# A change to a kernel

A Trainium2 kernel in raw Bass. Each change is traced through the code before it is run; then its result is given, and at the end why.

## The inputs

From the reference program:

~~~python
kernel_name = 'mk_xattn_ffn_d1_seqx_r4_e16d03'
~~~

The reference program's inputs, by name, type and shape:

~~~text
x: float32 [4, 512, 512]
ctx_2048: float32 [4, 512, 512]
L0_ffn_w_router: float32 [512, 128]
L0_ffn_w_gate: float32 [512, 2048]
L0_ffn_w_up: float32 [512, 2048]
L0_ffn_w_down: float32 [256, 512]
L0_ffn_amplitudes: float32 [128, 8, 2]
L0_ffn_expert_scale: float32 [128]
L0_ffn_shared_w_gate: float32 [512, 512]
L0_ffn_shared_w_up: float32 [512, 512]
L0_ffn_shared_w_down: float32 [512, 512]
~~~

## The kernel

This version passes the check below. Parts that the changes do not touch are left out, as marked.

~~~python
from contextlib import ExitStack
import concourse.bass as bass
from concourse import mybir
ALU = mybir.AluOpType
ACT = mybir.ActivationFunctionType
AX = mybir.AxisListType
F32 = mybir.dt.float32
F16 = mybir.dt.float16
BF16 = mybir.dt.bfloat16
U32 = mybir.dt.uint32
I32 = mybir.dt.int32
ABSMAX = bass.bass_isa.ReduceOp.absmax
# ... lines 13 to 24 left out
class Chain:
    def __init__(self, eng, sem, per_tile, t):
        self.eng, self.sem, self.per_tile, self.base, self.n = eng, sem, per_tile, per_tile * t, 0
# ... lines 28 to 30 left out
    def sync(self, back=0):
        self.eng.wait_ge(self.sem, self.base + (self.n - back))
    def end(self):
        assert self.n == self.per_tile, (self.n, self.per_tile)
def settle(eng, passed):
    eng.sem_inc(passed, 1)
def wait_at(eng, sem, value):
    if value > 0:
        eng.wait_ge(sem, value)
def build(nc, x, ctx, w_router, w_gate, w_up, w_down, amplitudes, expert_scale,
          s_gate, s_up, s_down, out):
    B, S, D = x.shape
    E = w_router.shape[1]
    I = w_down.shape[0]
    K = w_gate.shape[1] // I
    TOPK = 4
    KC = D // P
    NB = S // P
    TILES = B * NB
    CW = 512
    KPC = CW // I
    PAIRS = K // KPC
    IS = s_gate.shape[1]
    HW = I + IS
# ... lines 55 to 61 stand in the diff
        return max([m for m in range(1, n) if SLOT[m] == SLOT[n]], default=None)
    def slot_uses(n):
        return len([m for m in range(1, n + 1) if SLOT[m] == SLOT[n]])
    x_t = x.rearrange("b s d -> (b s) d")
    ctx_t = ctx.rearrange("b s d -> (b s) d")
    out_t = out.rearrange("b s d -> (b s) d")
    with ExitStack() as stack:
# ... lines 69 to 73 left out
        wgu = [sb(f"gate_up_{h}", [P, 2 * (PAIRS + 1), KC, CW], F16) for h in ("hi", "lo")]
# ... lines 75 to 77 left out
        w_back = sb("w_back", [P, CHUNKS])
# ... lines 79 to 139 left out
        before = sb("before", [P, E])
        picked = sb("picked", [P, E])
        weight = sb("weight", [P, E])
        weight_sum = sb("weight_sum", [P, 1])
        denom = sb("denom", [P, 1])
        inv_denom = sb("inv_denom", [P, 1])
        weightT = sb("weightT", [P, P])
        coef = sb("coef", [P, 2, K])
        silu = sb("silu", [P, 2, CW])
        part = sb("part", [P, 2, CW])
        hid = sb("hid", [P, 2, HW])
# ... lines 151 to 164 left out
        up_ps = [bank("up0"), bank("up1")]
        turn_ps = [bank("turn0"), bank("turn1")]
        even_ps, odd_ps = bank("even"), bank("odd")
        turned = [t[:].bitcast(F16) for t in turn_ps]
        SIDE = HW // 2
# ... lines 170 to 179 left out
        w_summed, w_lane, w_hi_done, w_ready = sem("w_summed"), sem("w_lane"), sem("w_hi_done"), sem("w_ready")
# ... lines 181 to 184 left out
        turned0, kept0, turned1, kept1 = sem("turned0"), sem("kept0"), sem("turned1"), sem("kept1")
# ... lines 186 to 194 left out
        coef_full, coef_done = sem("coef_full"), sem("coef_done")
        gate_full, up_full, silu_done = sem("gate_full"), sem("up_full"), sem("silu_done")
        up_read, mix_acc = sem("up_read"), sem("mix_acc")
        hid_step, h_hi_done = sem("hid_step"), sem("h_hi_done")
        out_scaled = sem("out_scaled")
        down_full, down_read = sem("down_full"), sem("down_read")
# ... lines 201 to 236 stand in the diff
            if n == 0:
                return wr[h][:].rearrange("p c w -> p (c w)")
            if n == DOWN:
                return wd[h][:].rearrange("p c w -> p (c w)")
            return wgu[h][:, n - 1].rearrange("p c w -> p (c w)")
        def w_staged(n):
            width = KC * E if n == 0 else HC * D if n == DOWN else KC * CW
            return y_out[:, 1, :] if n == 0 else stage[SLOT[n]][:, 0:width]
        def wait_scale(eng, n):
            group = [first <= n < end for first, end in GROUPS].index(True)
            eng.wait_ge(w_lane, W_LANE * (group + 1))
        def wait_ready(eng, n):
            eng.wait_ge(w_ready, n + 1)
        def wait_staged(eng, n):
            if n == 0:
                eng.wait_ge(router_in, 16)
            else:
                eng.wait_ge(stage_in[SLOT[n]], 16 * slot_uses(n) + (16 if n == DOWN else 0))
        def wait_ctx_rounded(eng, c):
            if c in (2, 3):
                eng.wait_ge(ctx_round_dve, CTX_ROUNDS * (c - 1))
            else:
                eng.wait_ge(ctx_round_pool, CTX_ROUNDS * (c + 1 if c < 2 else c - 1))
        block = stack.enter_context(nc.Block())
        @block.sync
        def _(sp):
# ... lines 263 to 271 left out
            def load_chunk(n):
# ... lines 273 to 282 left out
                def put(dst0, src):
                    kc = src.shape[0] // P
# ... lines 285 to 324 left out
            sp.wait_ge(stored[0], 16 * (TILES // 2))
            sp.wait_ge(stored[1], 16 * (TILES // 2))
        @block.gpsimd
        def _(pool):
# ... lines 329 to 336 left out
            def scale_ctx(c):
                pool.wait_ge(ctx_lane, CTX_LANE * (c // NB + 1))
                k = c % NB
                c4 = lambda a: a.rearrange("p (c n) -> p c n", c=KC)
                nc.gpsimd.tensor_tensor(c4(ctx_in[:, k]), c4(ctx_in[:, k]),
                                        ctx_mul[:, k].unsqueeze(2).to_broadcast([P, KC, P]), ALU.mult
                                        ).then_inc(ctx_scaled_pool, 1)
            def round_ctx(c):
# ... lines 345 to 349 left out
                if c >= 2:
                    pool.wait_ge(turned0, turn_of(HI, "ctx", c - 2) + 1)
                ch.did(nc.gpsimd.tensor_tensor(ctx_q[:, k % 2], ctx_in[:, k], ctx_m[:, k % 2], ALU.subtract))
                ch.end()
            def rstd_of(t):
                pool.wait_ge(stat_step, STAT_STEPS * (t + 1))
                nc.gpsimd.tensor_tensor(rstd[:], var[:], minus_half[:], ALU.pow).then_inc(rstd_done, 1)
            def round_x(t):
# ... lines 358 to 361 left out
                if t >= 1:
                    pool.wait_ge(turned1, turn_of(LO, "x", t - 1) + 1)
                ch.did(nc.gpsimd.tensor_tensor(x_q[:], x_v[:], x_m[:], ALU.subtract))
                ch.end()
            def rstd2_of(t):
                ch = Chain(pool, rstd2_done, RSTD_STEPS, t)
                pool.wait_ge(ln_step, LN_STEPS * t + 4)
                ch.did(nc.gpsimd.tensor_tensor(gain2[:], var2[:], minus_half[:], ALU.pow))
                ch.sync()
                ch.did(nc.gpsimd.tensor_tensor(shift2[:], neg_mean2[:], gain2[:], ALU.mult))
# ... lines 372 to 380 stand in the diff
                    return
                pool.wait_ge(mix_acc, done)
                nc.gpsimd.tensor_tensor(mixed, mixed, one, ALU.add).then_inc(mix_acc, 1)
                pool.wait_ge(mix_acc, done + 1)
                nc.gpsimd.tensor_tensor(mixed, mixed, two, ALU.add).then_inc(mix_acc, 1)
            pool.wait_ge(made, 6)
            rstd_of(0)
            round_ctx(0)
            round_ctx(1)
            round_x(0)
# ... lines 391 to 420 stand in the diff
            def sum_w(n):
                wait_staged(act, n)
                nc.scalar.activation(w_part(0, n).bitcast(BF16), w_staged(n), ACT.Abs,
                                     accum_out=w_max[:, n:n + 1]).then_inc(w_summed, 1)
            def scale_ctx(k):
                act.wait_ge(ctx_lane, CTX_LANE)
                for kc in range(KC):
                    part_k = ctx_in[:, k, kc * P:(kc + 1) * P]
                    ins = nc.scalar.activation(part_k, part_k, ACT.Copy, scale=ctx_mul[:, k, kc:kc + 1])
                ins.then_inc(ctx_scaled_act, 1)
            def split_w(n):
                wait_scale(act, n)
                nc.scalar.activation(w_part(0, n), w_staged(n), ACT.Copy, scale=w_scale[:, n:n + 1]
                                     ).then_inc(w_hi_done, 1)
            def keep_ctx(c):
                b, k = c // NB, c % NB
                act.wait_ge(turned0, turn_of(HI, "ctx", c) + 1)
                if c == NB:
                    wait_ready(act, DOWN)
                nc.scalar.copy(ctx_qT[:, b, :, k * P:(k + 1) * P],
                               turned[0].bitcast(BF16)[:, 0:KC * P].rearrange("p (c n) -> p c n", c=KC)
                               ).then_inc(kept0, 1)
            def norm1(t):
                act.wait_ge(rstd_done, t + 1)
                wait_at(act, xq_step, XQ_STEPS * (t - 1) + 5)
                nc.scalar.activation(y[:], x_in[:, t % 2, :], ACT.Identity, bias=neg_mean[:]).then_inc(y_done, 1)
                act.wait_ge(y_done, 2 * t + 1)
                nc.scalar.activation(y[:], y[:], ACT.Copy, scale=rstd[:]).then_inc(y_done, 1)
            def keep_x(t):
                act.wait_ge(turned1, turn_of(LO, "x", t) + 1)
                wait_at(act, att_full, KC * t)
                nc.scalar.copy(x_qT[:].rearrange("p c n -> p (c n)"), turned[1].bitcast(BF16)[:, 0:KC * P]
                               ).then_inc(kept1, 1)
            def norm2(t):
# ... lines 455 to 458 left out
                if t >= 1:
                    act.wait_ge(turned0, turn_of(HI, "z", t - 1) + 1)
                nc.scalar.activation(z[0][:], x2[:, t % 3, :], ACT.Identity, bias=shift2[:], scale=gain2[:]
                                     ).then_inc(z_hi_done, 1)
            def keep_z(t):
                for h, full, kept in ((HI, turned0, kept0), (LO, turned1, kept1)):
                    act.wait_ge(full, turn_of(h, "z", t) + 1)
                    nc.scalar.copy(zT[h][:, t % 2].rearrange("p c n -> p (c n)"), turned[h][:, 0:KC * P]
                                   ).then_inc(kept, 1)
            def exps(t):
                nc.scalar.preload_act_table(ACT.Exp)
                act.wait_ge(top_step, TOP_STEPS * t + 4)
                nc.scalar.activation(prob[:], logit[:], ACT.Exp, bias=neg_max[:], accum_out=prob_sum[:]
                                     ).then_inc(exp_done, 1)
                nc.scalar.preload_act_table(ACT.Silu)
            def keep_weight(t):
                act.wait_ge(weight_turned, t + 1)
                wait_at(act, coef_full, t)
                nc.scalar.copy(weightT[:], turn_ps[0][:, side]).then_inc(weightT_kept, 1)
            def silus(t, p):
                k = use(t, p)
                act.wait_ge(gate_full, k + 1)
                wait_at(act, up_read, k - 1)
                n = chunk(p)
                nc.scalar.activation(silu[:, k % 2, :], gate_ps[k % 2][:], ACT.Silu, scale=w_back[:, n:n + 1]
                                     ).then_inc(silu_done, 1)
            def abs_shared(t):
                act.wait_ge(up_read, use(t, -1) + 1)
                nc.scalar.activation(hid_abs[:], hid[:, t % 2, I:HW], ACT.Abs,
                                     accum_out=shared_sum[:, t % 2:t % 2 + 1]).then_inc(shared_abs, 1)
            def h_hi(t):
                act.wait_ge(hid_step, HID_STEPS * t + 5)
                if t >= 1:
                    act.wait_ge(turned0, turn_of(HI, "h", t - 1) + 1)
                nc.scalar.activation(hs[0][:], hid[:, t % 2, :], ACT.Copy, scale=hid_scale[:]
                                     ).then_inc(h_hi_done, 1)
            def keep_h(t, h):
                full, kept = ((turned0, kept0), (turned1, kept1))[h]
                act.wait_ge(full, turn_of(h, "h", t) + 1)
                wait_at(act, down_full, t)
                nc.scalar.copy(hT[h][:].rearrange("p c n -> p (c n)"), turned[h][:, 0:HW]).then_inc(kept, 1)
            norm1(0)
            sum_w(0)
# ... lines 502 to 555 stand in the diff
                h_hi(t - 1)
                keep_h(t - 1, HI)
# ... lines 558 to 566 stand in the diff
                    norm1(t + 2)
# ... lines 568 to 577 stand in the diff
                if front:
                    keep_weight(t + 1)
            h_hi(TILES - 1)
            keep_h(TILES - 1, HI)
            keep_h(TILES - 1, LO)
        @block.tensor
        def _(pe):
            HI_LO = ((0, 0), (0, 1), (1, 0))
            def bank_free(bank, kind, i):
                at = USES[bank].index((kind, i))
# ... lines 588 to 592 left out
                elif was == "coef":
                    pe.wait_ge(coef_done, n + 1)
# ... lines 595 to 598 left out
                elif was == "flip_w":
                    pe.wait_ge(w_lane, W_LANE * n + 1)
                elif was == "spread_w":
                    pe.wait_ge(w_lane, W_LANE * (n + 1))
                else:
                    pe.wait_ge((kept0, kept1)[bank], turn_of(bank, was, n) + 1)
            def flip_ctx(b):
                pe.wait_ge(ctx_maxed, NB * (b + 1))
                bank_free(LO, "flip_ctx", b)
                nc.tensor.transpose(turn_ps[1][0:NB * KC, side], ctx_max[:], ident32[:]).then_inc(lane_flipped, 1)
            def spread_ctx(b):
                pe.wait_ge(ctx_lane, CTX_LANE * b + 2)
                bank_free(LO, "spread_ctx", b)
                n = NB * KC
                nc.tensor.matmul(turn_ps[1][:, SIDE:SIDE + n], ones[0:n, :], lane_diag[0:n, 0:n], start=True, stop=True
                                 ).then_inc(lane_spread, 1)
            def flip_w(g):
                first, end = GROUPS[g]
                pe.wait_ge(w_summed, end)
                bank_free(LO, "flip_w", g)
                nc.tensor.transpose(turn_ps[1][0:end - first, side], w_max[:, first:end], ident32[:]
                                    ).then_inc(lane_flipped, 1)
            def spread_w(g):
                first, end = GROUPS[g]
                n = end - first
                pe.wait_ge(w_lane, W_LANE * g + 4)
                bank_free(LO, "spread_w", g)
                nc.tensor.matmul(turn_ps[1][:, SIDE:SIDE + n], ones[0:n, :], lane_diag[0:n, 0:n], start=True, stop=True
                                 ).then_inc(lane_spread, 1)
            def turn_ctx(c):
# ... lines 629 to 631 left out
                for kc in range(KC):
                    cols = slice(kc * P, (kc + 1) * P)
                    mm = nc.tensor.transpose(ps[:, cols], ctx_q[:, c % 2, cols], identb[:])
                mm.then_inc(turned0, 1)
            def turn_x(t):
                pe.wait_ge(x_round, X_ROUNDS * (t + 1))
                bank_free(LO, "x", t)
                ps = turned[1].bitcast(BF16)
                for kc in range(KC):
                    mm = nc.tensor.transpose(ps[:, kc * P:(kc + 1) * P], x_q[:, kc * P:(kc + 1) * P], identb[:])
                mm.then_inc(turned1, 1)
            def attend(t, kc):
                if kc == 0:
                    pe.wait_ge(kept1, turn_of(LO, "x", t) + 1)
                    pe.wait_ge(kept0, turn_of(HI, "ctx", t // NB * NB + NB - 1) + 1)
                    wait_at(pe, down_read, t - 2)
                elif kc == 1:
                    wait_at(pe, top_step, TOP_STEPS * (t - 1) + 1 if t else 0)
                else:
                    pe.wait_ge(att_step, ATT_STEPS * t + (kc - 1) * NB)
# ... lines 652 to 654 left out
            def turn_z(t, h):
# ... lines 656 to 665 left out
            def route(t):
                pe.wait_ge(kept0, turn_of(HI, "z", t) + 1)
                pe.wait_ge(kept1, turn_of(LO, "z", t) + 1)
# ... lines 669 to 672 left out
                for kc in range(KC):
                    for a, w in HI_LO:
                        mm = nc.tensor.matmul(odd_ps[:, 0:E], zT[a][:, t % 2, kc, :], wr[w][:, kc, :],
                                              start=(n == 0), stop=(n == 3 * KC - 1))
                        n += 1
                mm.then_inc(logit_full, 1)
            def pair(t, p, between={}):
                k, n = use(t, p), chunk(p)
                for i, (ps, full) in enumerate(((gate_ps[k % 2], gate_full), (up_ps[k % 2], up_full))):
                    m = 0
                    for kc in range(KC):
                        if KC * i + kc in between:
                            between[KC * i + kc]()
                        if kc == 0:
# ... lines 687 to 689 left out
                        for a, w in HI_LO:
                            mm = nc.tensor.matmul(ps[:], zT[a][:, t % 2, kc, :], wgu[w][:, n - 1 + i, kc, :],
# ... lines 692 to 694 left out
            def turn_h(t, h):
# ... lines 696 to 698 left out
                else:
                    pe.wait_ge(hid_step, HID_STEPS * (t + 1))
# ... lines 701 to 705 left out
            def turn_weight(t):
                pe.wait_ge(top_step, TOP_STEPS * (t + 1) - 2)
                bank_free(HI, "weight", t)
                nc.tensor.transpose(turn_ps[0][:, side], weight[:], ident32[:]).then_inc(weight_turned, 1)
            def coefs(t):
                pe.wait_ge(weightT_kept, t + 1)
                bank_free(HI, "coef", t)
                if t == 0:
                    pe.wait_ge(mix_step, MIX_STEPS)
                nc.tensor.matmul(turn_ps[0][:, SIDE:SIDE + K], weightT[:], mix[:], start=True, stop=True
                                 ).then_inc(coef_full, 1)
            def down(t):
                if t == 0:
                    wait_ready(pe, DOWN)
# ... lines 720 to 724 left out
                for a, w in HI_LO:
                    if w == 0:
                        pe.wait_ge((kept0, kept1)[a], turn_of(a, "h", t) + 1)
# ... lines 728 to 734 left out
            flip_ctx(0)
            spread_ctx(0)
            turn_ctx(0)
            turn_ctx(1)
            turn_x(0)
            turn_ctx(2)
            flip_w(0)
            turn_ctx(3)
# ... lines 743 to 802 stand in the diff
            down(TILES - 1)
        @block.vector
        def _(dve):
            def max_ctx(c):
                k = c % NB
                dve.wait_ge(ctx_loaded[k], 16 * (c // NB + 1))
                nc.vector.tensor_reduce(ctx_max[:, k * KC:(k + 1) * KC], ctx_in[:, k, :].rearrange("p (c n) -> p c n", c=KC),
                                        AX.X, ALU.max, apply_absolute_value=True).then_inc(ctx_maxed, 1)
            def lane_ctx(b):
                n = NB * KC
                ch = Chain(dve, ctx_lane, CTX_LANE, b)
                dve.wait_ge(lane_flipped, LANES.index(("ctx", b)) + 1)
# ... lines 815 to 818 left out
            def scales_ctx(ch, b):
                n = NB * KC
                rows = ctx_scale[:, b * NB:(b + 1) * NB, :].rearrange("p t c -> p (t c)")
                dve.wait_ge(lane_spread, LANES.index(("ctx", b)) + 1)
# ... lines 823 to 826 left out
            def scale_ctx(c):
# ... lines 828 to 838 left out
            def mask_ctx(c):
# ... lines 840 to 851 left out
            def round_ctx(c):
# ... lines 853 to 857 left out
                dve.wait_ge(turned0, turn_of(HI, "ctx", c - 2) + 1)
                ch.did(nc.vector.tensor_tensor(ctx_q[:, k % 2], ctx_in[:, k], ctx_m[:, k % 2], ALU.subtract))
                ch.end()
            def stats(t):
# ... lines 862 to 871 left out
            def quantise_x(t):
# ... lines 873 to 891 left out
            def attention(t, *kcs):
                dve.wait_ge(xq_step, XQ_STEPS * t + 4)
                for kc in kcs:
                    ch = Chain(dve, att_step, ATT_STEPS, t)
                    ch.n = kc * NB
                    dve.wait_ge(att_full, KC * t + (kc + 1))
                    ps = (even_ps, odd_ps)[kc % 2]
                    for nb in range(NB):
                        cols = slice(nb * P, (nb + 1) * P)
# ... lines 901 to 906 left out
            def stats2(t):
# ... lines 908 to 917 left out
            def z_lo(ch, t):
                dve.wait_ge(y2_done, t + 1)
                dve.wait_ge(z_hi_done, t + 1)
                if t >= 1:
                    dve.wait_ge(turned1, turn_of(LO, "z", t - 1) + 1)
                ch.did(nc.vector.tensor_tensor(z[1][:], y2[:], z[0][:], ALU.subtract))
                ch.end()
            def largest(t):
# ... lines 926 to 943 left out
            def pick(ch, t):
                ch.sync()
                dve.wait_ge(exp_done, t + 1)
                ch.did(nc.vector.scalar_tensor_tensor(weight[:], picked[:], 1.0, prob[:],
                                                      ALU.mult, ALU.mult, accum_out=weight_sum[:]))
                ch.sync()
                ch.did(nc.vector.scalar_tensor_tensor(denom[:], prob_sum[:], TOP_EPS, weight_sum[:],
                                                      ALU.mult, ALU.add))
                ch.sync()
                ch.did(nc.vector.reciprocal(inv_denom[:], denom[:]))
                ch.end()
# ... lines 955 to 971 stand in the diff
            def combine(t, p):
                k, n = use(t, p), chunk(p) + 1
                dve.wait_ge(up_full, k + 1)
                dve.wait_ge(silu_done, k + 1)
                if p < 0:
                    nc.vector.scalar_tensor_tensor(hid[:, t % 2, I:HW], up_ps[k % 2][:], w_back[:, n:n + 1],
# ... lines 978 to 989 stand in the diff
            def scale_h(t):
# ... lines 991 to 997 stand in the diff
                ch.did(nc.vector.tensor_scalar(hid_tmp[:], hid_max[:], shared_top[:], TO_2_14,
                                               ALU.max, ALU.mult))
                ch.sync()
# ... lines 1001 to 1005 left out
            def split_h(ch, t):
                dve.wait_ge(h_hi_done, t + 1)
                ch.sync()
                if t >= 1:
                    dve.wait_ge(turned1, turn_of(LO, "h", t - 1) + 1)
# ... lines 1011 to 1013 left out
            def finish(t):
# ... lines 1015 to 1019 left out
                nc.vector.scalar_tensor_tensor(y_out[:, t % 2, :], even_ps[:], out_scale[:], x2[:, t % 3, :],
                                               ALU.mult, ALU.add).then_inc(down_read, 1)
            def lane_w(g):
# ... lines 1023 to 1025 left out
                dve.wait_ge(lane_flipped, LANES.index(("w", g)) + 1)
# ... lines 1027 to 1033 left out
                ch.did(nc.vector.tensor_scalar(lane_diag[0:n, 0:n], ident32[0:n, 0:n], lane_unit[0:n], None, ALU.mult))
                return ch
            def scales_w(ch, g):
                first, end = GROUPS[g]
                one, ps = slice(first, end), turn_ps[1][:, SIDE:SIDE + end - first]
                dve.wait_ge(lane_spread, LANES.index(("w", g)) + 1)
                ch.did(nc.vector.reciprocal(w_scale[:, one], ps))
                ch.did(nc.vector.tensor_scalar(w_back[:, one], ps, 1.0 if first == DOWN else 1.0 / LN_GAIN, None, ALU.mult))
                ch.end()
            def scale_of_w(g):
                scales_w(lane_w(g), g)
            def lo_w(n):
                dve.wait_ge(w_hi_done, n + 1)
                wait_scale(dve, n)
                nc.vector.scalar_tensor_tensor(w_part(1, n), w_staged(n), w_scale[:, n:n + 1], w_part(0, n),
                                               ALU.mult, ALU.subtract).then_inc(w_ready, 1)
            def mixes():
                ch = Chain(dve, mix_step, MIX_STEPS, 0)
                dve.wait_ge(small_in, 32)
                ch.did(nc.vector.tensor_tensor(amp_sq[:], amp[:], amp[:], ALU.mult))
# ... lines 1054 to 1073 left out
            max_ctx(3)
            scales_ctx(lane_ctx(0), 0)
            scale_ctx(0)
            mask_ctx(0)
            scale_ctx(1)
            mask_ctx(1)
            quantise_x(0)
            mask_ctx(2)
            round_ctx(2)
            mask_ctx(3)
            round_ctx(3)
            scale_of_w(0)
# ... lines 1086 to 1138 stand in the diff
                split_h(hid_chain, s)
# ... lines 1140 to 1145 stand in the diff
                if ahead:
                    stats(t + 2)
                combine(t, 0)
# ... lines 1149 to 1170 stand in the diff
            split_h(scale_h(TILES - 1), TILES - 1)
            finish(TILES - 1)
_INS = ["x", "ctx_2048", "L0_ffn_w_router", "L0_ffn_w_gate", "L0_ffn_w_up", "L0_ffn_w_down",
        "L0_ffn_amplitudes", "L0_ffn_expert_scale", "L0_ffn_shared_w_gate", "L0_ffn_shared_w_up",
# ... lines 1175 to 1191 left out
~~~

## The check

Each version is built for the chip and then run in the instruction-level simulator with its race detector on. The run must end, and the outputs must be finite and agree with the reference within bounds. A version can fail by a data race, a semaphore race, a deadlock, NaN or inf, wrong values, a read of memory that it has not written, or a refusal by the build. The simulator fills memory that was never written with NaN and refuses most reads of bytes that still belong to an earlier tile.

## Change 1, to the kernel above

~~~diff
--- before.py
+++ after.py
@@ -55,7 +55,7 @@
     HC = HW // P
     CHUNKS = 2 + 2 * (PAIRS + 1)
     DOWN = CHUNKS - 1
-    GROUPS = [(0, 1)] + [(n, min(n + 2, CHUNKS)) for n in range(1, CHUNKS, 2)]
+    GROUPS = [(0, 3)] + [(n, min(n + 2, CHUNKS)) for n in range(3, CHUNKS, 2)]
     assert IS == CW and D == CW and E == P and NB == 4 and KPC == 2 and KC == 4
     SLOT = {1: 0, 2: 1, 3: 2, 4: 3, 5: 4, 6: 0, 7: 1, 8: 2, 9: 4, 10: 0, DOWN: 3}
     def slot_before(n):
@@ -201,36 +201,57 @@
         stored = [sem(f"stored{i}") for i in range(2)]
         CTX_LANE, CTX_MASKS, CTX_ROUNDS = 4, 2, 2
         STAT_STEPS, RSTD_STEPS, XQ_STEPS, X_ROUNDS, ATT_STEPS, LN_STEPS = 4, 2, 7, 2, 16, 5
-        TOP_STEPS, HID_STEPS, W_LANE, MIX_STEPS, MIX_ACC = 10, 6, 6, 6, 2 * PAIRS - 1
+        TOP_STEPS, HID_STEPS, W_LANE, MIX_STEPS = 10, 6, 6, 6
         HI, LO = 0, 1
         def lanes():
             out = [("ctx", 0)] + [("w", g) for g in range(len(GROUPS))]
             return out + [("ctx", b) for b in range(1, B)]
         LANES = lanes()
+        def ctx_turns(t):
+            j, b = t % NB, t // NB
+            c = (b + 1) * NB
+            if b + 1 >= B:
+                return [], []
+            if j == 1 and b > 0:
+                return [], [c, c + 1]
+            if j == 2:
+                return ([], [c + 2, c + 3]) if b > 0 else ([c, c + 1], [c + 2, c + 3])
+            return [], []
+        def ctx_lanes_in(t):
+            return t % NB == 0 and t > 0 and t // NB + 1 < B
         def uses0():
-            out = [("ctx", c) for c in range(NB)] + [("z", 0), ("weight", 0), ("coef", 0), ("z", 1), ("weight", 1)]
-            for t in range(1, TILES):
-                j, b, front = t % NB, t // NB, t + 1 < TILES
-                ctxs = [("ctx", (b + 1) * NB + k) for k in range(NB)] if j == 2 and b + 1 < B else []
-                out += [("coef", t), ("h", t - 1)] + ctxs[:2] + [("z", t + 1)] * front + ctxs[2:]
-                out += [("weight", t + 1)] * front
+            out = [("ctx", c) for c in range(NB)] + [("z", 0), ("weight", 0), ("coef", 0), ("z", 1), ("weight", 1), ("coef", 1)]
+            out += [("z", 2), ("weight", 2)]
+            for t in range(2, TILES):
+                front = t + 1 < TILES
+                early, late = ctx_turns(t)
+                out += [("coef", t)] + [("h", 0)] * (t == 2) + [("h", t - 1)] + [("ctx", c) for c in early]
+                out += [("z", t + 1)] * front + [("ctx", c) for c in late] + [("weight", t + 1)] * front
             return out + [("h", TILES - 1)]
         def uses1():
             def lane(what, i):
                 return [("flip_" + what, i), ("spread_" + what, i)]
-            out = lane("ctx", 0) + [("x", 0)] + lane("w", 0) + lane("w", 1) + lane("w", 2) + [("z", 0), ("x", 1)]
-            out += lane("w", 3) + lane("w", 4) + [("z", 1)] + lane("w", 5) + lane("w", 6)
-            for t in range(1, TILES):
-                j, b, front = t % NB, t // NB, t + 1 < TILES
-                ctxs = lane("ctx", b + 1) if j == 1 and b + 1 < B else []
-                out += [("x", t + 1)] * front + [("h", t - 1)] + ctxs[:1] + [("z", t + 1)] * front + ctxs[1:]
+            out = lane("ctx", 0) + [("x", 0)] + lane("w", 0) + [("z", 0), ("x", 1)] + lane("w", 1) + [("z", 1)]
+            out += lane("w", 2) + lane("w", 3) + [("x", 2)] + lane("w", 4) + lane("w", 5) + lane("ctx", 1) + [("z", 2)]
+            for t in range(2, TILES):
+                front = t + 1 < TILES
+                out += [("h", 0)] * (t == 2) + [("x", t + 1)] * front + [("h", t - 1)] + [("z", t + 1)] * front
+                if ctx_lanes_in(t):
+                    out += lane("ctx", t // NB + 1)
             return out + [("h", TILES - 1)]
         USES = [uses0(), uses1()]
         TURNS = [[use for use in uses if use[0] in ("ctx", "x", "z", "h")] for uses in USES]
         def turn_of(bank, kind, i):
             return TURNS[bank].index((kind, i))
+        PAIR_ORDER = [(t, p) for p in range(-1, PAIRS) for t in range(2)]
+        PAIR_ORDER += [(t, p) for t in range(2, TILES) for p in range(-1, PAIRS)]
+        MIX_ORDER = [(t, p) for t, p in PAIR_ORDER if p >= 0]
         def use(t, p):
-            return (PAIRS + 1) * t + (1 + p)
+            return PAIR_ORDER.index((t, p))
+        def mixed_at(t, p):
+            return MIX_ORDER.index((t, p))
+        def mix_count(n):
+            return sum(1 if p == 0 else 2 for t, p in MIX_ORDER[:n + 1])
         def chunk(p):
             return 1 + 2 * (p + 1)
         def w_part(h, n):
@@ -372,9 +393,9 @@
                 ch.end()
             def mix_parts(t, p):
                 pool.wait_ge(up_read, use(t, p) + 1)
-                mixed = hid[:, t % 2, 0:I]
-                one, two = part[:, p % 2, 0:I], part[:, p % 2, I:CW]
-                done = MIX_ACC * t + max(2 * p - 1, 0)
+                mixed, n = hid[:, t % 2, 0:I], mixed_at(t, p)
+                one, two = part[:, n % 2, 0:I], part[:, n % 2, I:CW]
+                done = mix_count(n - 1)
                 if p == 0:
                     wait_at(pool, hid_step, HID_STEPS * (t - 1))
                     nc.gpsimd.tensor_tensor(mixed, one, two, ALU.add).then_inc(mix_acc, 1)
@@ -391,30 +412,52 @@
             rstd_of(1)
             rstd2_of(0)
             round_x(1)
-            for t in range(TILES):
-                j, b = t % NB, t // NB
-                front, ahead, more = t + 1 < TILES, t + 2 < TILES, b + 1 < B
-                ctxs = [(b + 1) * NB + k for k in range(NB)]
-                if t >= 1:
-                    mix_parts(t - 1, 3)
-                if j == 2 and more:
-                    round_ctx(ctxs[0])
-                    round_ctx(ctxs[1])
+            rstd2_of(1)
+            mix_parts(0, 0)
+            rstd_of(2)
+            mix_parts(1, 0)
+            round_x(2)
+            mix_parts(0, 1)
+            mix_parts(1, 1)
+            rstd2_of(2)
+            mix_parts(0, 2)
+            rstd_of(3)
+            mix_parts(1, 2)
+            round_x(3)
+            mix_parts(0, 3)
+            for c in range(NB, 2 * NB):
+                scale_ctx(c)
+            for t in range(2, TILES):
+                b = t // NB
+                front, ahead = t + 1 < TILES, t + 2 < TILES
+                early, late = ctx_turns(t)
+                mix_parts(t - 1, 3)
+                for c in early:
+                    round_ctx(c)
+                if t % NB == 1 and b + 1 < B:
+                    for c in range((b + 1) * NB, (b + 2) * NB):
+                        scale_ctx(c)
+                if t % NB == 2 and b > 0:
+                    for c in late[:1]:
+                        round_ctx(c)
                 if front:
                     rstd2_of(t + 1)
                 mix_parts(t, 0)
                 if ahead:
                     rstd_of(t + 2)
-                if j == 1 and more:
-                    for c in ctxs:
-                        scale_ctx(c)
-                if j == 2 and more:
-                    round_ctx(ctxs[2])
-                    round_ctx(ctxs[3])
+                if t % NB == 2 and b > 0:
+                    for c in late[1:]:
+                        round_ctx(c)
                 mix_parts(t, 1)
                 if ahead:
                     round_x(t + 2)
+                if t % NB == 1 or b == 0:
+                    for c in late[:1]:
+                        round_ctx(c)
                 mix_parts(t, 2)
+                if t % NB == 1 or b == 0:
+                    for c in late[1:]:
+                        round_ctx(c)
             mix_parts(TILES - 1, 3)
         @block.scalar
         def _(act):
@@ -502,54 +545,68 @@
             scale_ctx(2)
             scale_ctx(3)
             sum_w(1)
-            for c in range(2):
-                keep_ctx(c)
+            keep_ctx(0)
+            sum_w(2)
+            keep_ctx(1)
             keep_x(0)
-            for c in range(2, NB):
-                keep_ctx(c)
+            keep_ctx(2)
+            keep_ctx(3)
+            split_w(1)
+            norm1(1)
+            split_w(2)
             split_w(0)
-            sum_w(2)
-            split_w(1)
-            split_w(2)
-            norm1(1)
+            norm2(0)
             sum_w(3)
+            keep_z(0)
             sum_w(4)
-            norm2(0)
-            keep_z(0)
+            keep_x(1)
             split_w(3)
+            silus(0, -1)
             split_w(4)
+            norm2(1)
+            abs_shared(0)
             exps(0)
+            keep_z(1)
             sum_w(5)
-            silus(0, -1)
-            abs_shared(0)
+            keep_weight(0)
             sum_w(6)
-            keep_weight(0)
-            keep_x(1)
+            silus(1, -1)
             split_w(5)
+            exps(1)
+            abs_shared(1)
+            split_w(6)
+            norm1(2)
             silus(0, 0)
-            split_w(6)
             sum_w(7)
+            keep_weight(1)
             sum_w(8)
-            norm2(1)
+            silus(1, 0)
             split_w(7)
+            split_w(8)
+            keep_x(2)
             silus(0, 1)
-            split_w(8)
             sum_w(9)
-            keep_z(1)
             sum_w(10)
-            norm1(2)
+            silus(1, 1)
             split_w(9)
+            split_w(10)
             silus(0, 2)
-            split_w(10)
-            exps(1)
+            norm2(2)
             sum_w(DOWN)
+            norm1(3)
+            silus(1, 2)
+            split_w(DOWN)
             silus(0, 3)
-            split_w(DOWN)
-            keep_weight(1)
-            for t in range(1, TILES):
-                j, b = t % NB, t // NB
-                front, ahead, more = t + 1 < TILES, t + 2 < TILES, b + 1 < B
-                ctxs = [(b + 1) * NB + k for k in range(NB)]
+            keep_z(2)
+            exps(2)
+            silus(1, 3)
+            h_hi(0)
+            keep_weight(2)
+            keep_h(0, HI)
+            keep_h(0, LO)
+            for t in range(2, TILES):
+                front, ahead = t + 1 < TILES, t + 2 < TILES
+                early, late = ctx_turns(t)
                 if front:
                     keep_x(t + 1)
                 silus(t, -1)
@@ -558,9 +615,8 @@
                 silus(t, 0)
                 keep_h(t - 1, LO)
                 abs_shared(t)
-                if j == 2 and more:
-                    keep_ctx(ctxs[0])
-                    keep_ctx(ctxs[1])
+                for c in early:
+                    keep_ctx(c)
                 if front:
                     norm2(t + 1)
                 if ahead:
@@ -568,10 +624,16 @@
                 silus(t, 1)
                 if front:
                     keep_z(t + 1)
+                if t % NB == 2 and t > NB:
+                    for c in late[:1]:
+                        keep_ctx(c)
                 silus(t, 2)
-                if j == 2 and more:
-                    keep_ctx(ctxs[2])
-                    keep_ctx(ctxs[3])
+                if t % NB == 2 and t > NB:
+                    for c in late[1:]:
+                        keep_ctx(c)
+                else:
+                    for c in late:
+                        keep_ctx(c)
                 if front:
                     exps(t + 1)
                 silus(t, 3)
@@ -743,60 +805,57 @@
             spread_w(0)
             for kc in range(KC):
                 attend(0, kc)
-            flip_w(1)
-            spread_w(1)
-            flip_w(2)
-            spread_w(2)
             turn_z(0, HI)
             turn_z(0, LO)
-            route(0)
-            pair(0, -1)
+            pair(0, -1, {2: lambda: route(0), 4: lambda: turn_x(1), 6: lambda: flip_w(1)})
+            for kc in range(KC):
+                attend(1, kc)
+            spread_w(1)
             turn_weight(0)
             coefs(0)
-            turn_x(1)
-            flip_w(3)
-            spread_w(3)
-            pair(0, 0, {4: lambda: attend(1, 0), 5: lambda: attend(1, 1), 6: lambda: attend(1, 2)})
-            attend(1, 3)
-            flip_w(4)
-            spread_w(4)
-            pair(0, 1)
             turn_z(1, HI)
             turn_z(1, LO)
-            flip_w(5)
-            spread_w(5)
-            route(1)
-            pair(0, 2)
-            flip_w(6)
-            spread_w(6)
-            turn_weight(1)
-            pair(0, 3)
-            for t in range(1, TILES):
-                j, b, s, u = t % NB, t // NB, t - 1, t + 1
-                front, more = u < TILES, b + 1 < B
-                ctxs = [(b + 1) * NB + k for k in range(NB)]
-                early = {0: lambda: coefs(t), 2: lambda: turn_x(u), 6: lambda: attend(u, 0), 7: lambda: attend(u, 1)}
-                pair(t, -1, early if front else {0: lambda: coefs(t)})
+            pair(1, -1, {2: lambda: route(1), 6: lambda: flip_w(2)})
+            pair(0, 0, {1: lambda: spread_w(2), 2: lambda: turn_weight(1), 4: lambda: coefs(1)})
+            pair(1, 0, {6: lambda: flip_w(3)})
+            pair(0, 1, {1: lambda: spread_w(3), 5: lambda: turn_x(2), 6: lambda: attend(2, 0), 7: lambda: attend(2, 1)})
+            pair(1, 1, {1: lambda: attend(2, 2), 3: lambda: attend(2, 3), 6: lambda: flip_w(4)})
+            pair(0, 2, {1: lambda: spread_w(4)})
+            pair(1, 2, {6: lambda: flip_w(5)})
+            pair(0, 3, {1: lambda: spread_w(5), 5: lambda: flip_ctx(1)})
+            pair(1, 3, {1: lambda: spread_ctx(1), 2: lambda: turn_z(2, HI), 3: lambda: turn_z(2, LO), 5: lambda: route(2)})
+            turn_weight(2)
+            for t in range(2, TILES):
+                s, u = t - 1, t + 1
+                front, lanes_now = u < TILES, ctx_lanes_in(t)
+                early, late = ctx_turns(t)
+                if t == 2:
+                    pair(t, -1, {0: lambda: coefs(t), 1: lambda: turn_h(0, HI), 2: lambda: turn_h(0, LO), 4: lambda: down(0),
+                                 5: lambda: turn_x(u), 6: lambda: attend(u, 0), 7: lambda: attend(u, 1)})
+                elif front:
+                    pair(t, -1, {0: lambda: coefs(t), 2: lambda: turn_x(u), 6: lambda: attend(u, 0), 7: lambda: attend(u, 1)})
+                else:
+                    pair(t, -1, {0: lambda: coefs(t)})
                 pair(t, 0, {1: lambda: turn_h(s, HI), 2: lambda: attend(u, 2), 3: lambda: turn_h(s, LO),
                             6: lambda: attend(u, 3)} if front else
                            {1: lambda: turn_h(s, HI), 3: lambda: turn_h(s, LO)})
                 down(s)
-                if j == 1 and more:
-                    pair(t, 1, {6: lambda: flip_ctx(b + 1)})
-                elif j == 2 and more:
-                    pair(t, 1, {1: lambda: turn_ctx(ctxs[0]), 5: lambda: turn_ctx(ctxs[1])})
+                if early:
+                    pair(t, 1, {1: lambda: turn_ctx(early[0]), 5: lambda: turn_ctx(early[1])})
                 else:
                     pair(t, 1)
-                if front:
-                    pair(t, 2, {1: lambda: turn_z(u, HI), 2: lambda: turn_z(u, LO), 6: lambda: route(u)})
-                else:
-                    pair(t, 2)
                 third = {6: lambda: turn_weight(u)} if front else {}
-                if j == 1 and more:
-                    third[0] = lambda: spread_ctx(b + 1)
-                if j == 2 and more:
-                    third[1] = lambda: turn_ctx(ctxs[2])
-                    third[4] = lambda: turn_ctx(ctxs[3])
+                second = {1: lambda: turn_z(u, HI), 2: lambda: turn_z(u, LO), 6: lambda: route(u)} if front else {}
+                if late and t % NB == 2 and t > NB:
+                    second[4] = lambda: turn_ctx(late[0])
+                    third[1] = lambda: turn_ctx(late[1])
+                elif late:
+                    third[1] = lambda: turn_ctx(late[0])
+                    third[3] = lambda: turn_ctx(late[1])
+                if lanes_now:
+                    third[1] = lambda: flip_ctx(t // NB + 1)
+                    third[5] = lambda: spread_ctx(t // NB + 1)
+                pair(t, 2, second)
                 pair(t, 3, third)
             turn_h(TILES - 1, HI)
             turn_h(TILES - 1, LO)
@@ -955,17 +1014,17 @@
             def coefficients(t):
                 dve.wait_ge(coef_full, t + 1)
                 dve.wait_ge(top_step, TOP_STEPS * (t + 1))
-                if t == 0:
-                    nc.vector.tensor_scalar(coef[:, 0], turn_ps[0][:, SIDE:SIDE + K], inv_denom[:], None, ALU.mult
+                if t < 2:
+                    nc.vector.tensor_scalar(coef[:, t], turn_ps[0][:, SIDE:SIDE + K], inv_denom[:], None, ALU.mult
                                             ).then_inc(coef_done, 1)
                     return
                 nc.vector.scalar_tensor_tensor(coef[:, t % 2], turn_ps[0][:, SIDE:SIDE + K], inv_denom[:], up_back[:],
                                                ALU.mult, ALU.mult).then_inc(coef_done, 1)
             def unscale_coef(p):
                 two = slice(KPC * p, KPC * (p + 1))
-                dve.wait_ge(coef_done, 1)
+                dve.wait_ge(coef_done, 2)
                 wait_scale(dve, chunk(p) + 1)
-                nc.vector.tensor_scalar(coef[:, 0, two], coef[:, 0, two], w_back[:, chunk(p) + 1:chunk(p) + 2], None, ALU.mult
+                nc.vector.tensor_scalar(coef[:, :, two], coef[:, :, two], w_back[:, chunk(p) + 1:chunk(p) + 2], None, ALU.mult
                                         ).then_inc(up_back_done, 1)
                 nc.vector.tensor_copy(up_back[:, two], w_back[:, chunk(p) + 1:chunk(p) + 2].to_broadcast([P, KPC])
                                       ).then_inc(up_back_done, 1)
@@ -978,12 +1037,13 @@
                                                    silu[:, k % 2, :], ALU.mult, ALU.mult).then_inc(up_read, 1)
                     return
                 dve.wait_ge(coef_done, t + 1)
-                if t == 0:
+                if t < 2:
                     dve.wait_ge(up_back_done, 2 * p + 1)
-                wait_at(dve, mix_acc, MIX_ACC * t + max(2 * (p - 2), 0) + 1 if p >= 2 else MIX_ACC * (t - 1) + (2 * (p + 2)))
+                m = mixed_at(t, p)
+                wait_at(dve, mix_acc, mix_count(m - 2))
                 for i in range(KPC):
                     cols = slice(i * I, (i + 1) * I)
-                    ins = nc.vector.scalar_tensor_tensor(part[:, p % 2, cols], up_ps[k % 2][:, cols],
+                    ins = nc.vector.scalar_tensor_tensor(part[:, m % 2, cols], up_ps[k % 2][:, cols],
                                                          coef[:, t % 2, KPC * p + i:KPC * p + i + 1], silu[:, k % 2, cols],
                                                          ALU.mult, ALU.mult)
                 ins.then_inc(up_read, 1)
@@ -991,7 +1051,7 @@
                 ch = Chain(dve, hid_step, HID_STEPS, t)
                 dve.wait_ge(shared_abs, t + 1)
                 ch.did(nc.vector.tensor_scalar(shared_top[:], shared_sum[:, t % 2:t % 2 + 1], SMALLEST, None, ALU.max))
-                dve.wait_ge(mix_acc, MIX_ACC * (t + 1))
+                dve.wait_ge(mix_acc, mix_count(mixed_at(t, PAIRS - 1)))
                 ch.did(nc.vector.tensor_reduce(hid_max[:], hid[:, t % 2, 0:I], AX.X, ALU.max,
                                                apply_absolute_value=True))
                 ch.sync()
@@ -1086,53 +1146,72 @@
             stats(1)
             attention(0, 0, 1, 2, 3)
             ln = stats2(0)
+            lo_w(1)
             lo_w(0)
+            z_lo(ln, 0)
+            quantise_x(1)
+            lo_w(2)
+            mixes()
+            top_chain = largest(0)
+            attention(1, 0, 1, 2, 3)
+            ln = stats2(1)
             scale_of_w(1)
-            mixes()
-            lo_w(1)
-            z_lo(ln, 0)
-            lo_w(2)
-            scale_of_w(2)
-            quantise_x(1)
-            pick(largest(0), 0)
+            pick(top_chain, 0)
             combine(0, -1)
             lo_w(3)
+            z_lo(ln, 1)
             coefficients(0)
             lo_w(4)
+            pick(largest(1), 1)
+            scale_of_w(2)
+            combine(1, -1)
+            coefficients(1)
             unscale_coef(0)
-            scale_of_w(3)
-            attention(1, 0, 1, 2, 3)
-            ln = stats2(1)
             lo_w(5)
             combine(0, 0)
-            z_lo(ln, 1)
+            stats(2)
             lo_w(6)
-            scale_of_w(4)
+            scale_of_w(3)
+            combine(1, 0)
             unscale_coef(1)
             lo_w(7)
+            quantise_x(2)
             combine(0, 1)
             lo_w(8)
-            stats(2)
+            attention(2, 0, 1)
+            combine(1, 1)
+            unscale_coef(2)
+            attention(2, 2, 3)
+            ln = stats2(2)
+            scale_of_w(4)
+            lo_w(9)
+            combine(0, 2)
+            z_lo(ln, 2)
+            stats(3)
+            lo_w(10)
+            combine(1, 2)
+            unscale_coef(3)
             scale_of_w(5)
-            unscale_coef(2)
-            top_chain = largest(1)
-            lo_w(9)
-            quantise_x(2)
-            lo_w(10)
-            combine(0, 2)
-            scale_of_w(6)
-            unscale_coef(3)
-            pick(top_chain, 1)
+            for c in range(NB, 2 * NB):
+                max_ctx(c)
+            combine(0, 3)
             lo_w(DOWN)
-            for t in range(1, TILES):
+            quantise_x(3)
+            scales_ctx(lane_ctx(1), 1)
+            hid_chain = scale_h(0)
+            top_chain = largest(2)
+            split_h(hid_chain, 0)
+            pick(top_chain, 2)
+            for t in range(2, TILES):
                 j, b, s, u = t % NB, t // NB, t - 1, t + 1
-                front, ahead, more = u < TILES, t + 2 < TILES, b + 1 < B
-                ctxs = [(b + 1) * NB + k for k in range(NB)]
+                front, ahead, lanes_now = u < TILES, t + 2 < TILES, ctx_lanes_in(t)
+                early, late = ctx_turns(t)
                 combine(s, 3)
-                if j == 2 and more:
-                    mask_ctx(ctxs[0])
-                    mask_ctx(ctxs[1])
+                for c in early:
+                    mask_ctx(c)
                 coefficients(t)
+                if t == 2:
+                    finish(0)
                 hid_chain = scale_h(s)
                 if front:
                     attention(u, 0)
@@ -1140,6 +1219,9 @@
                 if front:
                     attention(u, 1)
                 combine(t, -1)
+                if j == 2 and b > 0:
+                    for c in late:
+                        mask_ctx(c)
                 if front:
                     attention(u, 2, 3)
                     ln = stats2(u)
@@ -1149,22 +1231,22 @@
                 finish(s)
                 if front:
                     z_lo(ln, u)
-                if j == 1 and more:
-                    for c in ctxs:
-                        max_ctx(c)
                 if ahead:
                     quantise_x(t + 2)
-                if j == 1 and more:
-                    ctx_chain = lane_ctx(b + 1)
+                if lanes_now:
+                    for k in range(NB):
+                        max_ctx((b + 1) * NB + k)
                 combine(t, 1)
-                if j == 2 and more:
-                    mask_ctx(ctxs[2])
-                    mask_ctx(ctxs[3])
+                if j == 1 or b == 0:
+                    for c in late:
+                        mask_ctx(c)
                 if front:
                     top_chain = largest(u)
-                if j == 1 and more:
+                if lanes_now:
+                    ctx_chain = lane_ctx(b + 1)
+                combine(t, 2)
+                if lanes_now:
                     scales_ctx(ctx_chain, b + 1)
-                combine(t, 2)
                 if front:
                     pick(top_chain, u)
             combine(TILES - 1, 3)
~~~

### Trace

1. The diff, hunk by hunk.
- `GROUPS` starts with (0, 3), so chunks 0, 1 and 2 share one scale group (`w_lane`, `w_scale`, `w_back`).
- `ctx_turns`, `ctx_lanes_in`, `uses0` and `uses1` restate the order on banks turn0 and turn1. `PAIR_ORDER` and `MIX_ORDER` interleave tiles 0 and 1.
- `mix_parts` indexes `part` by mix order and `mix_acc` by `mix_count`.
- The Pool, Scalar, Tensor and Vector prologues are rewritten. They now cover tiles 0 and 1 together, and the loops start at t = 2.
- On Scalar, the splits into `w_part(0, n)` now run 1, 2, 0, counted on `w_hi_done`.
- `coefficients` leaves tiles 0 and 1 unscaled. `unscale_coef` rescales both slots of `coef`.
- `combine` and `scale_h` use the new mix counts.
- On Vector, the low halves now run `lo_w(1)`, `lo_w(0)`, `lo_w(2)`, counted on `w_ready`.

2. Groups. The code reads `wd` at n == DOWN, and `SLOT` lists chunks 1 to 10 and DOWN, so CHUNKS = 12 and PAIRS = 4. The groups are (0,3), (3,5), (5,7), (7,9), (9,11), (11,12), six in all. `LANES` follows their number. DOWN is still alone, so `1.0 if first == DOWN` picks only it. `flip_w(0)` waits `w_summed` >= 3. Does Scalar reach `sum_w(2)` without needing something behind `flip_w(0)`? It comes after `keep_ctx(0)`, which needs only `turn_ctx(0)`, and that precedes `flip_w(0)` on Tensor. No cycle arises there.

3. Turn banks at the start. `uses1` gives ctx lanes, x0, flip/spread w0, z0, x1, w1, z1, w2, w3, x2, w4, w5, ctx1, z2. Tensor issues `turn_z(0, LO)`, `turn_x(1)` in slot 4, `flip_w(1)` in slot 6, attend, `spread_w(1)`, `turn_z(1, LO)`, `flip_w(2)`, `spread_w(2)`, `flip_w(3)`, `spread_w(3)`, `turn_x(2)`, `flip_w(4)`, `spread_w(4)`, `flip_w(5)`, `spread_w(5)`, `flip_ctx(1)`, `spread_ctx(1)`, `turn_z(2, LO)`. The two lists agree. In `uses0`, z0, weight0, coef0, z1, weight1, coef1, z2, weight2 also match the issue order.

4. Mix counts. `MIX_ORDER` starts (0,0), (1,0), (0,1), (1,1), and so on up to (0,3) at 6 and (1,3) at 7. `mix_count(1)` = 2 and `mix_count(2)` = 4. Pool's `mix_parts(0, 1)` has n = 2, so `done` = `mix_count(1)` = 2, which is the total after both p = 0 instructions. `combine` at m = 2 writes part slot 0 after `mix_count(0)` = 1, so (0,0) has been read. `scale_h(0)` waits `mix_count(6)` = 1 + 1 + 5·2 = 12, the count after (0,3). Pool runs `mix_parts(0, 3)` before the loop, so that count arrives.

5. Pair order. Tensor runs (0,-1), (1,-1), (0,0), (1,0), up to (1,3), and then tile 2. Scalar's `silus` and Vector's `combine` use the same sequence; `combine(1, 3)` is the loop's `combine(s, 3)` at t = 2. Waiting for `up_read` >= k - 1 frees silu slot k % 2.

6. Coefficients. `unscale_coef(0)` waits `coef_done` >= 2 and stands after `coefficients(1)`, so both slots hold data. `combine(1, p)` reads after `up_back_done` >= 2p + 1, which the multiply of `unscale_coef(p)` raises. `coefficients(2)` reads `up_back` behind `top_step` >= 30, which `pick(top_chain, 2)` reaches after `unscale_coef(3)` on the same queue.

7. Weight splits. Scalar issues, in order: `split_w(1)`, `norm1(1)`, `split_w(2)`, `split_w(0)`, `norm2(0)`. Each split ends in `.then_inc(w_hi_done, 1)`. The counter values therefore mean:
- 1: chunk 1's high half is written.
- 2: chunk 2's high half is written.
- 3: chunk 0's high half is written.

Vector's `lo_w(n)` has `dve.wait_ge(w_hi_done, n + 1)`, and neither function is altered.

8. By hand on Vector: `lo_w(1)` waits for >= 2, so chunks 1 and 2 are written and its own read is safe. `lo_w(0)` follows and waits for >= 1, which is already met. It reads `w_part(0, 0)`, that is `wr[0]`, whose write is the third split. At count 2 that split may be unfinished. `wait_scale(dve, 0)` asks for `w_lane` >= 6, which Vector itself raises in `scale_of_w(0)`; Scalar waits for the same value before its splits, so it says nothing about them.

9. Does another wait before `lo_w(0)` carry the order? The events that follow `split_w(0)` on Scalar include `z_hi_done` from `norm2(0)`, `w_summed` 4 from `sum_w(3)`, and `keep_z(0)`. Vector's wait on `z_hi_done` is in `z_lo(ln, 0)`, after `lo_w(0)`. `attention(0, ...)` waits `xq_step` and `att_full`, which come from Vector and from Tensor's attend(0), fed by `keep_x(0)` and `keep_ctx(3)`, all ahead of the splits. The body of `stats2(0)` is left out, but it feeds `rstd2_of(0)` and hence `norm2(0)`, so it cannot depend on `norm2(0)`. The Trainium skill's overview states that engines run in parallel and meet only through semaphores. The read of `wr[0]` is thus unordered against Scalar's write.

10. Would run time hide it? `split_w(0)` covers 512 columns and starts directly behind `split_w(2)`. `lo_w(1)` covers KC·CW = 2048 columns and takes longer, so the bytes probably arrive in time and the values may be right. That is timing and not an order, and a race detector looks for the order.

11. `w_ready` under the same permutation. After `lo_w(1)` it is 1, after `lo_w(0)` 2, after `lo_w(2)` 3. Waiting for chunk 1 means >= 2, which covers chunks 0 and 1. `route(0)` sits in slot 2 of `pair(0, -1)`, behind the gate's use of chunk 1. The gate's ready wait is in left-out lines, but a wait of the `wait_ready` form would cover both. The permutation is harmless here, unlike on `w_hi_done`, where the two engines' orders differ.

12. Tail of the prologue. `keep_h(0, HI)` on Scalar needs `turn_h(0, HI)` in slot 1 of `pair(2, -1)`. That pair's slot 0 needs `coefs(2)`, so `weightT_kept` 3 from `keep_weight(2)`, which Scalar issues before `keep_h(0, HI)`. No cycle shows. The loader's order and waits are left out.

13. Weighing. Bank order, mix counts, pair order and coefficients hold in the printed lines. One fault stands: `lo_w(0)` reads `wr[0]` on a `w_hi_done` value that chunk 1's split meets, while `split_w(0)` is third. It lies early in the prologue, and the missing order is present on every schedule. The forecast is a data race on the router weights' high half.

Verdict before the run: it fails with a data race (chance of passing: 7 in 100).

### Result

The version failed with a data race.

~~~text
RaceCondition: Single-core race (core 0)
READ(router_hi) without proper synchronization with prior op WRITE(router_hi) which is Activation instruction #23, but this READ is only synchronized with Activation instructions through #22.
Prior Instruction I-775 : ACT Activation wait:S[w_lane]>=6 out=[dt.float16@router_hi_set:[[512, 128], [1, 512]]] in=[dt.float32@y_out_set+512:[[1024, 128], [1, 512]], 0, dt.float32@w_scale_set:[[12, 128], [1, 1]], 0] func=ActivationFunctionType.Copy  update:S[w_hi_done]++1
Current Instruction I-5376 : DVE TensorScalarPtr wait:S[w_lane]>=6 out=[dt.float16@router_lo_set:[[512, 128], [1, 512]]] in=[dt.float32@y_out_set+512:[[1024, 128], [1, 512]], dt.float32@w_scale_set:[[12, 128], [1, 1]], dt.float16@router_hi_set:[[512, 128], [1, 512]]] op0=AluOpType.mult reverse0=False op1=AluOpType.subtract reverse1=False apply_transpose=False is_tensor_scalar_addr=False is_scalar_tensor_tensor=True is_tensor_tensor_scan=False negate_second_output=False  update:S[w_ready]++1
~~~

## Trying a fix

Steps 7 to 9 found it. ACT #23, I-775, is `split_w(0)`, the third raise of `w_hi_done`; DVE I-5376 is `lo_w(0)`, covered only through #22. A repair can make `lo_w(0)` wait for 3, which leaves both rewritten orders alone.

~~~diff
--- before.py
+++ after.py
@@ -1104,5 +1104,5 @@
                 scales_w(lane_w(g), g)
             def lo_w(n):
-                dve.wait_ge(w_hi_done, n + 1)
+                dve.wait_ge(w_hi_done, 3 if n == 0 else n + 1)
                 wait_scale(dve, n)
                 nc.vector.scalar_tensor_tensor(w_part(1, n), w_staged(n), w_scale[:, n:n + 1], w_part(0, n),
~~~

Count 3 is raised by `split_w(0)` itself, so the read of `router_hi` is ordered. `lo_w(1)` and `lo_w(2)` keep 2 and 3, which cover their splits. No cycle arises: `split_w(0)` directly follows `split_w(2)`, needs only the scale group that Vector made earlier, and precedes `norm2(0)`. The remaining risk is a second fault in the rewritten prologue or in left-out loader waits; the other printed orders held, so a pass is likely. Chance of passing: 85 in 100.

The patched version read memory that it had not written, or went out of bounds.

~~~text
RuntimeError: Attempt to read data for sbuf tensor zT_hi (id: 68) accessed memory that's uninitialized
~~~

### A second try, on top of the first

The first fault is gone; one that it hid shows. `zT_hi` is likely `zT[HI]`. `pair(0, -1)` now precedes `route(0)`, whose `kept0` and `kept1` waits formerly guarded it; `pair(1, -1)` likewise. `pair` must wait itself. Printed lines also hold cycles. `abs_shared(0)` precedes the `exps(0)` that `pick` needs before `combine(0, -1)`. `keep_z(1)` precedes `keep_weight(0)`, yet `coefs(0)` precedes `turn_z(1, HI)`. `split_w(5)` precedes `exps(1)`, while `scale_of_w(2)` follows that `pick`. `norm1(2)` precedes `silus(0, 0)`, yet `rstd_of(2)` follows `mix_parts(0, 0)`. Finally `mix_count(-2)` slices `[:-1]`, so `combine(0, 0)` waits for nearly all mixes. Reordering Scalar alone and clamping the slice keeps the interleaving.

~~~diff
--- before.py
+++ after.py
@@ -252,5 +252,5 @@
             return MIX_ORDER.index((t, p))
         def mix_count(n):
-            return sum(1 if p == 0 else 2 for t, p in MIX_ORDER[:n + 1])
+            return sum(1 if p == 0 else 2 for t, p in MIX_ORDER[:max(n + 1, 0)])
         def chunk(p):
             return 1 + 2 * (p + 1)
@@ -565,20 +565,20 @@
             split_w(4)
             norm2(1)
+            exps(0)
             abs_shared(0)
-            exps(0)
+            keep_weight(0)
             keep_z(1)
             sum_w(5)
-            keep_weight(0)
             sum_w(6)
             silus(1, -1)
+            exps(1)
             split_w(5)
-            exps(1)
             abs_shared(1)
             split_w(6)
-            norm1(2)
             silus(0, 0)
             sum_w(7)
             keep_weight(1)
             sum_w(8)
+            norm1(2)
             silus(1, 0)
             split_w(7)
@@ -741,4 +741,7 @@
             def pair(t, p, between={}):
                 k, n = use(t, p), chunk(p)
+                if p < 0:
+                    pe.wait_ge(kept0, turn_of(HI, "z", t) + 1)
+                    pe.wait_ge(kept1, turn_of(LO, "z", t) + 1)
                 for i, (ps, full) in enumerate(((gate_ps[k % 2], gate_full), (up_ps[k % 2], up_full))):
                     m = 0
~~~

The waits in `pair` follow both `turn_z` calls and name counts that `keep_z` raises, so `zT` is written before the first product. With the Scalar order changed, the printed prologue walks through to `pair(2, -1)` without a cycle, and `combine(0, 0)` waits for nothing. The risk lies in left-out lines: the loader's order, its waits for staging slots, and operands whose guards assumed the old order. Several hidden faults already make another plausible. Chance of passing: 60 in 100.

The patched version passed the check.

The run confirms the patch as a whole; no hunk was tested alone, and the patched version was not run on a chip. It cures the faults and keeps the interleaving, giving up the earlier Scalar places of `abs_shared(0)`, `norm1(2)`, `keep_z(1)` and `split_w(5)`. "`combine(0, 0)` waits for nothing" is false: it still waits for `up_full`, `silu_done`, `coef_done` and `up_back_done`. "That `pick`" should be `pick(largest(1), 1)`. The first forecast's "the other printed orders held" was false. The missing guard in `pair` was inferred around left-out lines. `wait_ready` for chunk 0 still takes count 1, which `lo_w(1)` meets; what covers `route(0)` is its place behind the gate's use of chunk 1, whose ready wait is not printed.

## Why change 1 failed

A counter reaching n + 1 shows that chunk n is finished only if chunk n is among the first n + 1 chunks issued; this follows from `.then_inc(w_hi_done, 1)` and the wait in `lo_w`. The earlier kernel split 0, 1, 2, so the same line protected chunk 0.

The second run adds a rule: a consumer moved ahead of the call that waited on its behalf needs that wait itself, unless another wait already orders it. Before the change `route(0)` stood in front of `pair(0, -1)` and waited for both halves of `zT` on the same queue.

The overview page of the Trainium skill calls unsynchronized concurrent access a real hazard, so a chip is exposed to wrong low router weights. Timing might hide it; not run.

The trace in hindsight. Steps 7 to 9 decided the first fault; the message confirms them. Step 13's "One fault stands" is false, as is its finding that the mix counts hold. `combine` at m = 0 calls `mix_count(-2)`, whose slice drops only the last entry: a hang. Step 4 checked m = 2 but not m = 0.

The trace also followed none of the four Scalar waits that close cycles: `abs_shared(0)` before `exps(0)`, `keep_z(1)` before `keep_weight(0)`, `split_w(5)` before `exps(1)`, and `norm1(2)` before `silus(0, 0)`. The last runs through Pool's `mix_parts(0, 0)`, which needs `combine(0, 0)`. The patched version has none of these. No run showed these hangs by themselves.

The second run stopped on a read of unwritten bytes of `zT_hi`; its message does not name the reading instruction. Step 11 noticed that `route(0)` stands in slot 2 of `pair(0, -1)`, but weighed only `w_ready` and not the `kept0` and `kept1` waits that moved with it. Step 10's timing is a guess; step 11's gate wait rests on left-out lines.

To carry over. When work counted on one semaphore is issued in a new order, recompute each waiter's value from the issue position instead of the item number. In the same change, evaluate count helpers at their smallest arguments, look for consumers that relied on a wait in a call now issued later, and follow the blocking waits across engines after each reordering.
